# A change to a kernel

A Trainium2 kernel in Tile. Each change is traced through the code before it is run; then its result is given, and at the end why.

## The inputs

From the reference program:

~~~python
kernel_name = 'mk_sandwich_d1_jaxref_r4_263028'
_drawn_inputs = setup_inputs
def setup_inputs(seed: int=0):
    np.random.seed(seed)
    _w = jnp.asarray
    def _L0_attn_setup():
        import jax, jax.numpy as jnp
        import numpy as np
        B, S, DM = (2, 512, 512)
        H, KVH, HD = (16, 4, 128)
        REP = H // KVH
        ROPE_BASE = 10000.0
        EPS = 1e-06
        def _rope_tables(seq_len, dim):
            inv_freq = 1.0 / ROPE_BASE ** (jnp.arange(0, dim, 2, dtype=jnp.float32) / dim)
            t = jnp.arange(seq_len, dtype=jnp.float32)
            freqs = jnp.outer(t, inv_freq)
            emb = jnp.concatenate([freqs, freqs], -1)
            return (jnp.cos(emb), jnp.sin(emb))
        def _rotate_half(x):
            d = x.shape[-1] // 2
            return jnp.concatenate([-x[..., d:], x[..., :d]], axis=-1)
        key = jax.random.key(seed)
        k0, k1, k2, k3, k4 = jax.random.split(key, 5)
        w = lambda k, o, i: jax.random.normal(k, (o, i), jnp.float32) * (1.0 / np.sqrt(i))
        return {'x': jax.random.normal(k0, (B, S, DM), jnp.float32), 'Wq': w(k1, H * HD, DM), 'Wk': w(k2, KVH * HD, DM), 'Wv': w(k3, KVH * HD, DM), 'Wo': w(k4, DM, H * HD)}
    _L0_attn_in = _L0_attn_setup()
    def _L0_ffn_setup():
        import jax, jax.numpy as jnp
        import numpy as np
        def _sparsify_2to4(h):
            B, S, I = h.shape
            g = h.reshape(B, S, I // 4, 4)
            a = jnp.abs(g)
            _, idx = jax.lax.top_k(a, 2)
            pos = jnp.arange(4)
            mask = (pos == idx[..., 0:1]) | (pos == idx[..., 1:2])
            return (g * mask.astype(g.dtype)).reshape(B, S, I)
        key = jax.random.key(seed)
        k1, k2, k3, k4 = jax.random.split(key, 4)
        B, S, H, I = (4, 512, 512, 2048)
        x = jax.random.normal(k1, (B, S, H), dtype=jnp.float32)
        w_gate = jax.random.normal(k2, (H, I), dtype=jnp.float32) / np.sqrt(H)
        w_up = jax.random.normal(k3, (H, I), dtype=jnp.float32) / np.sqrt(H)
        w_down = jax.random.normal(k4, (I, H), dtype=jnp.float32) / np.sqrt(I)
        return {'x': x, 'w_gate': w_gate, 'w_up': w_up, 'w_down': w_down}
    _L0_ffn_in = _L0_ffn_setup()
    _d = {'L0_attn_x': _L0_attn_in['x'], 'L0_attn_Wq': _L0_attn_in['Wq'], 'L0_attn_Wk': _L0_attn_in['Wk'], 'L0_attn_Wv': _L0_attn_in['Wv'], 'L0_attn_Wo': _L0_attn_in['Wo'], 'L0_ffn_w_gate': _L0_ffn_in['w_gate'], 'L0_ffn_w_up': _L0_ffn_in['w_up'], 'L0_ffn_w_down': _L0_ffn_in['w_down']}
    _x0 = _d['L0_attn_x']
    _d['L0_attn_x'] = jax.random.normal(jax.random.fold_in(jax.random.key(seed), 1), (2, 1024, 512), dtype=_x0.dtype)
    del _x0
    return _d
def setup_inputs(seed=0):
    import zlib
    import numpy as np
    out = dict(_drawn_inputs(seed))
    spreads = {}
    factors = {}
    for name, (base, spread) in spreads.items():
        noise = np.random.default_rng([zlib.crc32(name.encode()), seed]).standard_normal(out[name].shape)
        drawn = base * np.exp(spread * noise) if base else spread * noise
        out[name] = jnp.asarray(drawn.astype(out[name].dtype))
    for name, factor in factors.items():
        out[name] = (out[name] * factor).astype(out[name].dtype)
    return out
~~~

## The kernel

This version passes the check below. Parts that the changes do not touch are left out, as marked.

~~~python
from contextlib import ExitStack
from functools import partial
import concourse.bass as bass
import concourse.tile as tile
from concourse import mybir
from concourse._compat import with_exitstack
from concourse.masks import make_identity
F32 = mybir.dt.float32
BF16 = mybir.dt.bfloat16
AF = mybir.ActivationFunctionType
ALU = mybir.AluOpType
PSUM = bass.MemoryType.PSUM
P = 128
B, S, DM = 2, 1024, 512
H, KVH, HD = 16, 4, 128
REP = H // KVH
DFF = 2048
NIC = DM // P
NC = S // P
NT = B * NC
NJB = DFF // 512
NM = NT // 4
LN_EPS = 1e-5
DEN_EPS = 1e-6
FACTORS = {1: (0, 0), 2: (1, 1), 3: (4, 2), 4: (2, 6), 5: (6, 3), 6: (3, 4), 7: (5, 5)}
@with_exitstack
def kernel_body(
# ... lines 28 to 30 left out
    wq: bass.AP,
    wk: bass.AP,
    wv: bass.AP,
    wo: bass.AP,
    w_gate: bass.AP,
    w_up: bass.AP,
    w_down: bass.AP,
    rope: bass.AP,
    out: bass.AP,
):
    nc = tc.nc
# ... lines 42 to 47 stand in the diff
    nc.gpsimd.memset(causal, 1.0)
    nc.gpsimd.affine_select(
        out=causal,
        in_=causal,
        compare_op=ALU.is_ge,
        fill=0.0,
        base=0,
# ... lines 55 to 62 stand in the diff
    ]
    d_dram = dram.tile([P, 7, NJB, 512], F32, name="d_dram")
    wkv_dram = dram.tile([P, 7, 2, 256], F32, name="wkv_dram")
    wq_dram = dram.tile([P, 7, 2, 512], F32, name="wq_dram")
    wo_dram = dram.tile([P, 7, 4, 256], F32, name="wo_dram")
    xf_dram = [dram.tile([P, 7, 2, P], F32, name=f"xf{c}") for c in range(NC)]
    qb_dram, ob_dram = (
        [[dram.tile([P, 4 * P], F32, name=f"{of}{k}{i}") for i in range(4)] for k in range(2)]
        for of in ("qb", "ob")
    )
    y_dram = [dram.tile([P, B, DM], F32, name=f"y{c}") for c in range(NC)]
# ... lines 74 to 92 stand in the diff
            return t[:, 0 : shape[1] * shape[2]].rearrange("p (h d) -> p h d", d=shape[2])
        def keep(b, name):
            t = keeps.tile(shape, F32, tag="keep", name=name)
            nc.scalar.copy(t, b)
            return t
        b = bank("cb")
        product(b, 1, True)
        s1 = keep(b, "u1")
        yield
        a = bank("ca")
        product(a, 2, True)
        nc.vector.tensor_tensor(c11, s1, a, ALU.add)
        yield
# ... lines 106 to 123 stand in the diff
        while live:
            live = [r for r in live if next(r, live) is not live]
    pool = {}
    half = [P, 2, 256]
    def place(m, tt):
        return tt // 2, 2 * m + tt % 2
    def combinations(t, b11, b12, b21, b22, engine=None):
        nc.vector.tensor_tensor(t[:, 0], b12, b11, ALU.subtract)
        nc.vector.tensor_tensor(t[:, 1], b22, t[:, 0], ALU.subtract)
        nc.vector.tensor_tensor(t[:, 2], b21, t[:, 1], ALU.subtract)
        (engine or nc.gpsimd).tensor_tensor(b12, b22, b12, ALU.subtract)
        return [b11, b21, b22, t[:, 0], t[:, 1], b12, t[:, 2]]
    def load_x2(m):
        xts = []
        for c in range(2 * m, 2 * m + 2):
            t = pool["fx"].tile([P, B, DM], F32, tag="fx", name="fx")
            nc.sync.dma_start(out=t, in_=x2_dram[c])
            xts.append(t)
        return [xts[tt % 2][:, tt // 2, :] for tt in range(4)]
    def ffn_normalize(xts):
        xns = []
        for tt in range(4):
            mean, rs = layernorm_scale(xts[tt], "f")
            xn = pool["ln"].tile([P, NIC, P], F32, tag="ln", name="fxn")
            normalize(xn.rearrange("p c d -> p (c d)"), xts[tt], mean, rs)
            xns.append(xn)
        return xns
    def ffn_input(xns, psum, tag, engine=None):
        xnT = pool["xs"].tile([P, NIC, 4 * P], F32, tag="fxnT", name="fxnT")
        for tt in range(4):
            pt = psum.tile([P, NIC, P], F32, tag=tag, name="psx")
            for j in range(NIC):
                nc.tensor.transpose(pt[:, j, :], xns[tt][:, j, :], ident)
            nc.scalar.copy(xnT[:, :, tt * P : (tt + 1) * P], pt)
            yield
        t = pool["xs"].tile([P, 3, 2, 256], F32, tag="fxt", name="fxt")
        yield combinations(
            t,
            xnT[:, 0:2, 0:256],
            xnT[:, 0:2, 256:512],
            xnT[:, 2:4, 0:256],
            xnT[:, 2:4, 256:512],
            engine,
        )
    def load_gu(weights, i):
        w = pool["ring"].tile([P, 2, 2, P], F32, tag="gu", name="wgu")
        of = weights[:, FACTORS[i][0], :]
        nc.sync.dma_start(out=w.rearrange("p k j c -> p (k j c)"), in_=of)
        return w
    def project_ffn(load, xf):
        def product(bank, i, start):
            xi = FACTORS[i][1]
            w = load(i)
            for j in range(2):
                for k in range(2):
                    nc.tensor.matmul(
# ... lines 180 to 184 left out
                        skip_group_check=True,
                    )
        return product
    def gate(xf, jb, s, psum, load=None):
        def done(g21):
            nc.scalar.activation(s[:, 1::2, 0:256], g21, AF.Silu)
        yield from strassen(
            (psum, pool["keeps"]),
            half,
            project_ffn(load or partial(load_gu, gu_dram[jb][0]), xf),
            s[:, 0::2, 0:256],
            s[:, 0::2, 256:512],
            s[:, 1::2, 256:512],
            done,
        )
        nc.scalar.activation(s[:, 1::2, 256:512], s[:, 1::2, 256:512], AF.Silu)
        nc.scalar.activation(s[:, 0::2, :], s[:, 0::2, :], AF.Silu)
    def up(xf, jb, s, h, psum):
        def done(u21):
            nc.vector.tensor_tensor(h[:, 1::2, 0:256], s[:, 1::2, 0:256], u21, ALU.mult)
        yield from strassen(
# ... lines 206 to 211 left out
            done,
# ... lines 213 to 215 left out
    def hidden(xf, jb, s=None):
        h = pool["h"].tile([P, 4, 512], F32, tag="h", name="h")
        if s is None:
            s = new_s("s")
            together(gate(xf, jb, s, pool["ps"]), up(xf, jb, s, h, pool["ps"]))
        else:
            together(up(xf, jb, s, h, pool["ps"]))
# ... lines 223 to 230 left out
        nc.vector.tensor_tensor(
            g0, a[:, 0:1, :].broadcast_to([P, 3, 512]), a[:, 1:4, :], ALU.is_ge
        )
        g1 = pool["m"].tile([P, 2, 512], BF16, tag="g1", name="g1")
        nc.vector.tensor_tensor(
            g1, a[:, 1:2, :].broadcast_to([P, 2, 512]), a[:, 2:4, :], ALU.is_ge
# ... lines 237 to 240 left out
        nc.vector.tensor_tensor(n[:, 0, :], g0[:, 0, :], g0[:, 1, :], ALU.add)
        nc.vector.tensor_tensor(n[:, 0, :], n[:, 0, :], g0[:, 2, :], ALU.add)
        nc.vector.tensor_tensor(n[:, 1, :], g1[:, 0, :], g0[:, 0, :], ALU.subtract)
        nc.vector.tensor_tensor(n[:, 1, :], n[:, 1, :], g1[:, 1, :], ALU.add)
        nc.vector.tensor_tensor(n[:, 2, :], g2, g0[:, 1, :], ALU.subtract)
        nc.vector.tensor_tensor(n[:, 2, :], n[:, 2, :], g1[:, 0, :], ALU.subtract)
        nc.vector.tensor_tensor(n[:, 3, :], g2, g1[:, 1, :], ALU.add)
        nc.vector.tensor_tensor(n[:, 3, :], n[:, 3, :], g0[:, 2, :], ALU.add)
        kept = ((2.0, ALU.is_ge), (1.0, ALU.is_ge), (0.0, ALU.is_ge), (1.0, ALU.is_le))
        for r, (count, op) in enumerate(kept):
            nc.vector.scalar_tensor_tensor(
                h[:, r, :], n[:, r, :], count, h[:, r, :], op, ALU.mult
            )
        t = pool["h"].tile([P, 3, 2, 256], F32, tag="ht", name="ht")
# ... lines 255 to 276 stand in the diff
                (pool["ps"], pool["keeps"]),
                half,
                product,
                y[:, 0:2, 0:256],
# ... lines 281 to 295 stand in the diff
    rctx = ctx.enter_context(ExitStack())
    def left(name, bufs, **more):
        return actx.enter_context(
            tc.tile_pool(name=name, bufs=bufs, reuse_waits="tile", **more)
        )
    def right(name, bufs):
        return rctx.enter_context(
            tc.tile_pool(name=name, bufs=bufs, side="right", reuse_waits="tile")
        )
    wo_pool = left("a_wo", 1)
    xp = left("a_x", 2)
    kv = left("a_kv", 2)
    qp = left("a_q", 2)
    ap_ = left("a_o", 1)
    stp = left("a_state", 2)
    ps_mm = left("ps_mm", 4, space=PSUM)
    ps_tr = left("ps_tr", 1, space=PSUM)
# ... lines 313 to 316 left out
    ln = right("a_ln", 2)
    rawp = right("a_raw", 2)
    def load_x(c):
        t = xp.tile([P, B, DM], F32, tag="x", name="x")
        nc.sync.dma_start(out=t, in_=x[:, c * P : (c + 1) * P, :].rearrange("b p d -> p b d"))
        return t
    def rows(w, first, blocks, col, width):
        return w[first * P : (first + blocks) * P, col : col + width].rearrange(
            "(k p) o -> p k o", p=P
        )
    def kv_quarter(gp, i, k):
        return rows((wk, wv)[i], 2 * k, 2, gp * 256, 256)
    def q_quarter(gp, i, k):
        return rows(wq, 2 * k, 2, (2 * gp + i) * 512, 512)
    def o_quarter(gp, i, k):
        return rows(wo, (2 * gp + k) * 4, 4, i * 256, 256)
    def new_factors(name, blocks, width):
        return (wo_pool if name == "wo" else wp).tile([P, 7, blocks, width], F32, tag=name, name=name)
    def sums(t, engine):
# ... lines 336 to 343 stand in the diff
            yield
# ... lines 345 to 361 stand in the diff
        for to, of in src(q):
            nc.sync.dma_start(out=to, in_=of)
        return view(q), dst
    def prepare(units):
        loaded = prepare_load(*units[0])
        written = None
        yield
        for n in range(len(units)):
            (a11, a12, a21, a22), dst = loaded
            if written:
                written()
            for k, a in enumerate((a11, a12, a22)):
                nc.sync.dma_start(out=dst(k), in_=a)
            yield
            if n + 1 < len(units):
                loaded = prepare_load(*units[n + 1])
            nc.gpsimd.tensor_tensor(a22, a21, a22, ALU.add)
            nc.gpsimd.tensor_tensor(a21, a11, a21, ALU.subtract)
            yield
            nc.gpsimd.tensor_tensor(a11, a22, a11, ALU.subtract)
            nc.gpsimd.tensor_tensor(a12, a12, a11, ALU.subtract)
            def written(dst=dst, sums=(a11, a12, a21, a22)):
                for k, a in enumerate(sums):
                    nc.sync.dma_start(out=dst(3 + k), in_=a)
            yield
        written()
    def whole(of):
        return lambda q: [(q, of)]
    def quarters(quarter, part):
        def src(q):
            for n, (i, k) in enumerate(((0, 0), (0, 1), (1, 0), (1, 1))):
                of = quarter(1, i, k)[:, part]
                yield q[:, n, :].rearrange("p (k c) -> p k c", c=of.shape[2]), of
        return src
# ... lines 396 to 405 left out
    def into_d(jb):
# ... lines 407 to 411 left out
    def prepare_all():
        yield from sums(wo_sb, nc.gpsimd)
        units = []
        for quarter, t, parts in (
            (kv_quarter, wkv_dram, (slice(0, 2),)),
            (q_quarter, wq_dram, (slice(0, 1), slice(1, 2))),
            (o_quarter, wo_dram, (slice(0, 2), slice(2, 4))),
        ):
            for part in parts:
                units.append((quarters(quarter, part), view_quarters, part_of(t, part)))
        for jb in range(NJB):
            for i, w in enumerate((w_gate, w_up)):
                units.append((whole(columns(w, jb)), view_gu, into_gu(gu_dram[jb][i])))
        for jb in range(NJB):
            of = w_down[jb * 512 : (jb + 1) * 512, :].rearrange("(p r) o -> p r o", r=4)
            units.append((whole(of), view_d, into_d(jb)))
        yield from prepare(units)
    preparing = prepare_all()
    def transposed(src):
        t = ps_tr.tile([P, 4, P], F32, tag="tr", name="pst")
# ... lines 432 to 435 left out
        t = qp.tile([P, 4, REP, 32], F32, tag="blocks", name="blocks", bufs=4)
# ... lines 437 to 451 left out
    def by_block(t):
        return t.rearrange("p h (u t) -> p h u t", t=32)
    xf = {}
    def step_normalize(n):
        xns = []
        for b in range(B):
            mean, rs = layernorm_scale(xt[n][:, b, :], "a")
            normalize(xt[n][:, b, :], xt[n][:, b, :], mean, rs)
            xns.append(xt[n][:, b, :].rearrange("p (c d) -> p c d", c=NIC))
        return xns
    def step_input(n, xns, batches=range(B)):
        if 0 in batches:
            xf[n] = ln.tile([P, 7, 2, P], F32, tag="xf", name="xf")
        t = xf[n]
        for b in batches:
            pt = transposed(xns[b])
            if b == 0:
                nc.scalar.copy(t[:, 0:2].rearrange("p q k d -> p (q k) d"), pt)
            else:
                nc.vector.tensor_tensor(t[:, 3], pt[:, 0:2, :], t[:, 0], ALU.subtract)
                nc.scalar.copy(t[:, 2], pt[:, 2:4, :])
        if 1 in batches:
            nc.vector.tensor_tensor(t[:, 4], t[:, 2], t[:, 3], ALU.subtract)
            nc.vector.tensor_tensor(t[:, 5], t[:, 4], t[:, 0], ALU.subtract)
            nc.vector.tensor_tensor(t[:, 6], t[:, 1], t[:, 4], ALU.subtract)
            nc.sync.dma_start(out=xf_dram[n], in_=t)
    def step_input_again(n):
        t = ln.tile([P, 7, 2, P], F32, tag="xf", name="xf")
        nc.sync.dma_start(out=t, in_=xf_dram[n - NC])
        xf[n] = t
    def project(w, x_):
        def product(bank, i, start):
            wi, xi = FACTORS[i]
            for k in range(2):
                nc.tensor.matmul(
                    bank.rearrange("p h d -> p (h d)"),
                    x_[:, xi, k, :],
                    w[:, wi, k, :],
                    start=(start and k == 0),
                    stop=(k == 1),
                    skip_group_check=True,
                )
# ... lines 494 to 503 stand in the diff
            u.rearrange("p h (t d) -> p (h t) d", t=2),
            src.rearrange("p h (t d) -> p (h t) d", t=2),
            cos,
            ALU.mult,
        )
        nc.vector.tensor_tensor(
            r.rearrange("p h (t d) -> p h t d", t=2),
            src.rearrange("p h (t d) -> p h t d", t=2)[:, :, ::-1, :],
            sin,
            ALU.mult,
        )
        nc.gpsimd.tensor_tensor(u, u, r, ALU.add)
        nc.scalar.activation(r, u, AF.Relu, scale=-1.0)
        nc.scalar.activation(r, r, AF.Exp, scale=-1.0)
        nc.vector.scalar_tensor_tensor(dst, u, 0.0, r, ALU.max, ALU.add)
# ... lines 519 to 525 stand in the diff
        v1[n] = v
        yield from strassen_a(
            256,
            project(weights[n // NC][0], xf[n]),
            raw[:, 0:2, :],
            raw[:, 2:4, :],
            v[:, 2:4, 0:HD],
# ... lines 533 to 550 stand in the diff
            project(weights[n // NC][1], xf[n]),
            raw[0],
            raw[2],
            raw[1],
            lambda t: feature(2, t),
        )
        for i, _ in enumerate(run):
            if i == 1:
                feature(0, raw[0])
            elif i == 4:
                feature(1, raw[1])
            elif i == 6:
                feature(3, raw[2])
            yield
    state = {}
    qT, am, o, blocks, landed = {}, {}, {}, {}, {}
    def q_store(n, i):
        store_blocks(q_blocks.pop((n, i)), qb_dram[n % 2][i])
# ... lines 569 to 575 stand in the diff
        b, j = GROUPS[i]
        sc = ps_sc.tile([P, REP, P], F32, tag="sc", name="sc")
        nc.tensor.matmul(
            sc.rearrange("p h t -> p (h t)"),
            kT[n][:, 2 * b + j, :],
            qT[n, i].rearrange("p h t -> p (h t)"),
            start=True,
            stop=True,
        )
        t = qp.tile([P, REP, P], F32, tag="am", name="am")
        nc.vector.tensor_tensor(
            t, sc, causal.unsqueeze(1).broadcast_to([P, REP, P]), ALU.mult
        )
        am[n, i] = t
    def attend(n, i):
        b, j = GROUPS[i]
        c = n % NC
        v = v1[n][:, 2 * b + j, :]
        nm = ps_nm.tile([P, 2, 512], F32, tag="nm", name="nm")
        nmv = nm[:, :, 0 : 2 * (HD + 1)].rearrange("p i (j d) -> p i j d", j=2)
        q, a = qT.pop((n, i)), am.pop((n, i))
        for h in range(REP):
            dst = nmv[:, h // 2, h % 2, :]
            if c > 0:
                nc.tensor.matmul(dst, q[:, h, :], state[b, j], start=True, stop=False)
            nc.tensor.matmul(dst, a[:, h, :], v, start=(c == 0), stop=True)
        if c < NC - 1:
            ds = nm[:, 0, 2 * (HD + 1) : 3 * (HD + 1)]
            nc.tensor.matmul(ds, kf[n][:, 2 * b + j, :], v, start=True, stop=True)
        den = small.tile([P, 2, 2], F32, tag="den", name="den")
        nc.vector.tensor_scalar_add(den, nmv[:, :, :, HD], DEN_EPS)
        nc.vector.reciprocal(den, den)
        t = qp.tile([P, REP, HD], F32, tag="o", name="o", bufs=1)
        for h in range(REP):
            nc.scalar.activation(
                t[:, h, :],
                nmv[:, h // 2, h % 2, 0:HD],
# ... lines 613 to 615 left out
        if n + 1 < STEPS:
            blocks[n, i] = turned(t)
        else:
            o[n, i] = t
        if c < NC - 1:
            new = stp.tile([P, HD + 1], F32, tag=f"s{b}{j}", name="state")
            if c == 0:
                nc.scalar.copy(new, ds)
            else:
                nc.vector.tensor_tensor(new, ds, state[b, j], ALU.add)
# ... lines 626 to 632 stand in the diff
        of[n, place] = t
        return t
    def o_store(n, i):
        store_blocks(blocks.pop((n, i)), ob_dram[n % 2][i])
    def o_load(n, i):
        landed["o", n, i] = load_blocks(ob_dram[n % 2][i])
    def o_copy(n, i, t=None):
        t = landed.pop(("o", n, i)) if t is None else t
        if i < 3:
# ... lines 642 to 653 stand in the diff
        gp, c = n // NC, n % NC
        w = weights[gp][2]
        def product(bank, i, start):
            wi, xi = FACTORS[i]
            for k in range(4):
                nc.tensor.matmul(
                    bank.rearrange("p h d -> p (h d)"),
                    of[n, xi][:, k, :],
                    w[:, wi, k, :],
                    start=(start and k == 0),
                    stop=(k == 3),
                    skip_group_check=True,
                )
        y = ap_.tile([P, B, DM], F32, tag="y", name="y", bufs=2)
        if gp == 1:
            part = ap_.tile([P, B, DM], F32, tag="part", name="ypart")
            nc.sync.dma_start(out=part, in_=y_dram[c])
            xr = load_x(c)
        yield from strassen_a(
            256,
            product,
            heads(y[:, 0, 0:256]),
            heads(y[:, 1, 0:256]),
            heads(y[:, 1, 256:512]),
            lambda t: nc.scalar.copy(heads(y[:, 0, 256:512]), t),
        )
        if gp == 0:
            later.append(lambda: nc.sync.dma_start(out=y_dram[c], in_=y))
            return
        for b in range(B):
# ... lines 684 to 698 stand in the diff
    def finish(g):
# ... lines 700 to 706 stand in the diff
        xts = load_x2(0)
        loaded = [
            {i: load_gu(gu_dram[jb][0], i) for i in (1, 2, 6, 5, 7, 4, 3)} for jb in range(2)
        ]
        return xts, loaded, ffn_normalize(xts)
    with tc.manual_schedule(
        engines={mybir.EngineType.PE, mybir.EngineType.Pool, mybir.EngineType.SP}
# ... lines 714 to 870 stand in the diff
            tc.tile_pool(name=f"f_{name}", bufs=bufs, reuse_waits="tile", **more)
        )
    late("wd", 3)
    late("h", 4)
    late("m", 1)
    late("y", 1)
    late("ps", 8, space=PSUM)
    for m in range(NM):
        hf = [hidden(xf, jb, gates.pop(0) if gates else None) for jb in range(NJB)]
# ... lines 880 to 888 stand in the diff
    import numpy as _np
    import concourse.bacc as _bacc
    import concourse.tile as _tile
    from concourse import mybir as _mybir
    from concourse.bass_utils import run_bass_kernel_spmd as _run
    given = {name: _np.asarray(a) for name, a in inputs.items()}
    def grouped(w):
        return w.reshape(DM, NJB, P, 4).transpose(0, 1, 3, 2).reshape(DM, DFF)
    inv_freq = _np.float32(1.0) / _np.float32(10000.0) ** (
        _np.arange(0, HD, 2, dtype=_np.float32) / _np.float32(HD)
    )
    freqs = _np.outer(_np.arange(S, dtype=_np.float32), inv_freq)
    cos, sin = _np.cos(freqs), _np.sin(freqs)
    laid_out = {
        "x": given["L0_attn_x"],
        "wq": given["L0_attn_Wq"].T,
        "wk": given["L0_attn_Wk"].T,
        "wv": given["L0_attn_Wv"].T,
        "wo": given["L0_attn_Wo"].T,
# ... lines 908 to 910 left out
        "rope": _np.stack([cos, -sin, sin], axis=1),
# ... lines 912 to 914 left out
    for name, a in laid_out.items():
        a = _np.ascontiguousarray(a)
        arrays[f"in_{name}_dram"] = a
        args.append(
            nc.dram_tensor(
                f"in_{name}_dram", a.shape, _mybir.dt.from_np(a.dtype), kind="ExternalInput"
            ).ap()
        )
    args.append(
        nc.dram_tensor("out_0_dram", (B, S, DM), _mybir.dt.float32, kind="ExternalOutput").ap()
# ... lines 925 to 929 left out
~~~

## The check

Each version is built for the chip and then run in the instruction-level simulator with its race detector on. The run must end, and the outputs must be finite and agree with the reference within bounds. A version can fail by a data race, a semaphore race, a deadlock, NaN or inf, wrong values, a read of memory that it has not written, or a refusal by the build. The simulator fills memory that was never written with NaN and refuses most reads of bytes that still belong to an earlier tile. Tile gives a tile its slot at its first write; tiles of one tag take their slots in the order in which the code first writes them, while other ready work may be reordered; a deadlock over slots is found when the kernel is built. The race detector takes semaphore waits and drains, with what follows from them, as order. Queue order serves between TensorE's matmuls and transposes, except in the row-tile case below; on another engine it does not order a compute instruction's write after an earlier compute instruction's read, whatever the distance. It also counts as data races, when nothing orders them, two engines on one PSUM bank and 32-partition quadrant, reads included; two matmuls from different row tiles of one tiling mode into one bank and quadrant; and two Pool instructions in which different Q7 cores both read or both write the same 16 partitions, the cores being counted from each operand's start partition. A wait on an engine's compute instruction covers its earlier compute instructions. Most reads of SBUF or PSUM bytes last written under another tensor's name are refused, padding included.

## Change 1, to the kernel above

~~~diff
--- before.py
+++ after.py
@@ -42,6 +42,8 @@
     const = ctx.enter_context(tc.tile_pool(name="const", bufs=1))
     small = ctx.enter_context(tc.tile_pool(name="small", bufs=3))
     dram = ctx.enter_context(tc.tile_pool(name="dram", bufs=1, space=bass.MemoryType.DRAM))
+    eps = const.tile([P, 1], F32, name="eps")
+    nc.gpsimd.memset(eps, LN_EPS)
     ident = const.tile([P, P], F32, name="ident")
     make_identity(nc, ident)
     causal = const.tile([P, P], F32, name="causal")
@@ -55,8 +57,6 @@
         pattern=[[1, P]],
         channel_multiplier=-1,
     )
-    eps = const.tile([P, 1], F32, name="eps")
-    nc.gpsimd.memset(eps, LN_EPS)
     gu_dram = [
         [dram.tile([P, 7, 512], F32, name=f"gs{jb}"), dram.tile([P, 7, 512], F32, name=f"us{jb}")]
         for jb in range(NJB)
@@ -74,19 +74,24 @@
     x2_dram = [dram.tile([P, B, DM], F32, name=f"x2_{c}") for c in range(NC)]
     def columns(w, j):
         return w[:, j * 512 : (j + 1) * 512].rearrange("(c p) o -> p c o", p=P)
-    def layernorm_scale(src, tag):
-        st = small.tile([P, nc.vector.BN_STATS_DIM], F32, tag=f"st{tag}", name="st")
-        nc.vector.bn_stats(st, src)
+    def layernorm_stats(src, tag):
+        st = small.tile([P, 2, nc.vector.BN_STATS_DIM], F32, tag=f"st{tag}", name="st")
+        nc.vector.bn_stats(st[:, 0, :], src)
+        return st
+    def layernorm_scale(src, tag, st=None):
+        if st is None:
+            st = layernorm_stats(src, tag)[:, 0:1, :]
+        else:
+            nc.vector.bn_stats(st[:, 1, :], src)
         mv = small.tile([P, nc.vector.BN_AGGR_DIM], F32, tag=f"mv{tag}", name="mv")
         nc.vector.bn_aggr(mv, st)
-        sd = small.tile([P, 1], F32, tag=f"sd{tag}", name="sd")
-        nc.scalar.activation(sd, mv[:, 1:2], AF.Sqrt, bias=eps)
         rs = small.tile([P, 1], F32, tag=f"rs{tag}", name="rs")
-        nc.vector.reciprocal(rs, sd)
+        nc.scalar.activation(rs, mv[:, 1:2], AF.Sqrt, bias=eps)
+        nc.vector.reciprocal(rs, rs)
         return mv[:, 0:1], rs
     def normalize(dst, src, mean, rs):
         nc.vector.tensor_scalar(dst, src, mean, rs, ALU.subtract, ALU.mult)
-    def strassen(pools, shape, product, c11, c12, c22, done):
+    def strassen(pools, shape, product, c11, c12, c22, done, split=False):
         psum, keeps = pools
         def bank(name):
             t = psum.tile([P, 512], F32, tag="mm", name=name)
@@ -106,18 +111,22 @@
         product(b, 6, False)
         s2 = keep(b, "u2")
         yield
-        e = bank("ce")
+        rows = range(shape[1]) if split else [slice(0, shape[1])]
+        es = [bank("ce")[:, r] for r in rows]
+        e = es if split else es[0]
         product(e, 5, True)
         yield
         product(b, 7, False)
         s3 = keep(b, "u3")
-        nc.vector.tensor_tensor(c22, s3, e, ALU.add)
+        for r, er in zip(rows, es):
+            nc.vector.tensor_tensor(c22[:, r], s3[:, r], er, ALU.add)
         yield
         product(b, 4, False)
         done(b)
         yield
         product(e, 3, False)
-        nc.vector.tensor_tensor(c12, s2, e, ALU.add)
+        for r, er in zip(rows, es):
+            nc.vector.tensor_tensor(c12[:, r], s2[:, r], er, ALU.add)
         yield
     def together(*runs):
         live = list(runs)
@@ -255,22 +264,25 @@
         return combinations(
             t, h[:, 0:2, 0:256], h[:, 0:2, 256:512], h[:, 2:4, 0:256], h[:, 2:4, 256:512]
         )
-    def down(hf):
+    def down(hf, last):
         def product(bank, i, start):
             wi, hi = FACTORS[i]
             w = pool["wd"].tile([P, NJB, 2, 256], F32, tag="wd", name="wd")
             nc.sync.dma_start(out=w.rearrange("p b k c -> p b (k c)"), in_=d_dram[:, wi])
-            for jb in range(NJB):
-                for j in range(2):
-                    for k in range(2):
-                        nc.tensor.matmul(
-                            bank[:, j, :],
-                            hf[jb][hi][:, k, j * P : (j + 1) * P],
-                            w[:, jb, k, :],
-                            start=(start and jb == 0 and j == 0 and k == 0),
-                            stop=(jb == NJB - 1 and j == 1 and k == 1),
-                            skip_group_check=True,
-                        )
+            split = isinstance(bank, list)
+            blocks = [(jb, j) for jb in range(NJB) for j in range(2)]
+            if split:
+                blocks.sort(key=lambda block: block[1])
+            for jb, j in blocks:
+                for k in range(2):
+                    nc.tensor.matmul(
+                        bank[j] if split else bank[:, j, :],
+                        hf[jb][hi][:, k, j * P : (j + 1) * P],
+                        w[:, jb, k, :],
+                        start=(start and jb == 0 and k == 0 and (split or j == 0)),
+                        stop=(jb == NJB - 1 and (split or j == 1) and k == 1),
+                        skip_group_check=True,
+                    )
         y = pool["y"].tile([P, 4, DM], F32, tag="y", name="y")
         together(
             strassen(
@@ -281,15 +293,19 @@
                 y[:, 2:4, 0:256],
                 y[:, 2:4, 256:512],
                 lambda t: nc.scalar.copy(y[:, 0:2, 256:512], t),
+                last,
             )
         )
         return y
-    def ffn_output(m, tt, xt_, y):
+    def ffn_output(m, tt, xt_, y, last):
         b, c = place(m, tt)
-        mean, rs = layernorm_scale(y, "y")
+        if last:
+            mean, rs = layernorm_scale(y[:, 0:256], "y", layernorm_stats(y[:, 256:512], "y"))
+        else:
+            mean, rs = layernorm_scale(y, "y")
         yn = pool["ln"].tile([P, DM], F32, tag="ln", name="fyn")
         normalize(yn, y, mean, rs)
-        nc.gpsimd.tensor_tensor(yn, xt_, yn, ALU.add)
+        (nc.vector if last else nc.gpsimd).tensor_tensor(yn, xt_, yn, ALU.add)
         nc.sync.dma_start(out=out[b, c * P : (c + 1) * P, :], in_=yn)
     STEPS = 2 * NC
     actx = ctx.enter_context(ExitStack())
@@ -336,8 +352,8 @@
         a11, a12, a22, s2, s4, s3, s1 = (t[:, i] for i in range(7))
         for o, i0, i1, op in (
             (s1, s3, a22, ALU.add),
+            (s2, s1, a11, ALU.subtract),
             (s3, a11, s3, ALU.subtract),
-            (s2, s1, a11, ALU.subtract),
             (s4, a12, s2, ALU.subtract),
         ):
             engine.tensor_tensor(o, i0, i1, op)
@@ -345,17 +361,23 @@
     def load_quarters(t, quarter, engines):
         for n, (place, i, k) in enumerate(((0, 0, 0), (1, 0, 1), (5, 1, 0), (2, 1, 1))):
             engines[n % len(engines)].dma_start(out=t[:, place], in_=quarter(0, i, k))
-    xt = {0: load_x(0)}
+    def load_rope(n):
+        t = rawp.tile([P, 3, HD // 2], F32, tag="rope", name="rope")
+        c = n % NC
+        nc.sync.dma_start(out=t, in_=rope[c * P : (c + 1) * P])
+        rope_sb[n] = t
+    xt, rope_sb = {}, {}
+    xt[0] = xp.tile([P, B, DM], F32, tag="x", name="x")
+    for b, engine in enumerate((nc.sync, nc.scalar)):
+        engine.dma_start(out=xt[0][:, b, :], in_=x[b, 0:P, :])
     wkv_sb = new_factors("wkv", 2, 256)
     load_quarters(wkv_sb, kv_quarter, (nc.scalar, nc.sync))
     wq_sb = new_factors("wq", 2, 512)
-    load_quarters(wq_sb, q_quarter, (nc.scalar, nc.sync))
-    rope_sb = rawp.tile([P, NC, 3, HD // 2], F32, name="rope_sb", bufs=1)
-    nc.scalar.dma_start(out=rope_sb, in_=rope.rearrange("(c p) t d -> p c t d", p=P))
-    xt[1] = load_x(1)
+    load_quarters(wq_sb, q_quarter, (nc.sync, nc.scalar))
+    load_rope(0)
+    root = const.tile([P, 1], F32, name="root")
+    nc.scalar.activation(root, eps, AF.Sqrt)
     wo_sb = new_factors("wo", 4, 256)
-    load_quarters(wo_sb, o_quarter, (nc.sync,))
-    xt[2] = load_x(2)
     weights = {0: (wkv_sb, wq_sb, wo_sb)}
     def prepare_load(src, view, dst):
         q = prep.tile([P, 4, 512], F32, tag="q", name="wraw")
@@ -494,10 +516,10 @@
         return product
     def strassen_a(width, product, c11, c12, c22, done):
         return strassen((ps_mm, qp), [P, width // HD, HD], product, c11, c12, c22, done)
-    def features(src, c, dst):
+    def features(src, n, dst):
         half = HD // 2
-        cos = rope_sb[:, c, 0, :].unsqueeze(1).broadcast_to([P, 8, half])
-        sin = rope_sb[:, c, 1:3, :].unsqueeze(1).broadcast_to([P, 4, 2, half])
+        cos = rope_sb[n][:, 0, :].unsqueeze(1).broadcast_to([P, 8, half])
+        sin = rope_sb[n][:, 1:3, :].unsqueeze(1).broadcast_to([P, 4, 2, half])
         u = rawp.tile([P, 4, HD], F32, tag="u", name="u")
         r = rawp.tile([P, 4, HD], F32, tag="r", name="r")
         nc.vector.tensor_tensor(
@@ -519,7 +541,6 @@
     kf, kT, v1, q_blocks = {}, {}, {}, {}
     GROUPS = ((0, 0), (1, 1), (0, 1), (1, 0))
     def kv_products(n):
-        c = n % NC
         raw = rawp.tile([P, 4, HD], F32, tag="raw", name="kraw", bufs=4)
         v = kv.tile([P, 4, HD + 1], F32, tag="v1", name="v1")
         nc.gpsimd.memset(v[:, :, HD : HD + 1], 1.0)
@@ -533,18 +554,17 @@
             lambda t: nc.scalar.copy(v[:, 0:2, 0:HD], t),
         )
         f = kv.tile([P, 4, HD], F32, tag="kf", name="kf")
-        features(raw, c, f)
+        features(raw, n, f)
         kf[n] = f
     def k_transposed(n):
         t = kv.tile([P, 4, P], F32, tag="kT", name="kT")
         nc.scalar.copy(t, transposed(kf[n]))
         kT[n] = t
     def q_products(n):
-        c = n % NC
         raw = [rawp.tile([P, REP, HD], F32, tag="raw", name="qraw", bufs=4) for _ in range(3)]
         def feature(i, src):
             f = qp.tile([P, REP, HD], F32, tag="qf", name="qf", bufs=1)
-            features(src, c, f)
+            features(src, n, f)
             q_blocks[n, i] = turned(f)
         run = strassen_a(
             512,
@@ -569,7 +589,7 @@
     def q_load(n, i):
         landed["q", n, i] = load_blocks(qb_dram[n % 2][i])
     def q_copy(n, i):
-        t = qp.tile([P, REP, P], F32, tag="qT", name="qT")
+        t = qp.tile([P, REP, P], F32, tag="qT", name="qT", bufs=3)
         nc.scalar.copy(by_block(t), landed.pop(("q", n, i)))
         qT[n, i] = t
     def scores(n, i):
@@ -626,7 +646,7 @@
             state[b, j] = new
     def heads(t):
         return t.rearrange("p (h d) -> p h d", d=HD)
-    later = []
+    later, last = [], []
     of = {}
     def factor(n, place, bufs):
         t = ap_.tile([P, REP, P], F32, tag=f"of{place}", name="of", bufs=bufs)
@@ -642,12 +662,15 @@
             place = (0, 2, 1)[i]
             nc.scalar.copy(by_block(factor(n, place, 1 if place == 1 else 2)), t)
         else:
-            t1, t2, t3, t4 = (factor(n, 3 + k, 1) for k in range(4))
-            nc.vector.tensor_tensor(by_block(t1), t, by_block(of[n, 0]), ALU.subtract)
-            nc.vector.tensor_tensor(t2, of[n, 2], t1, ALU.subtract)
-            t3_engine = nc.gpsimd if n + 1 < STEPS else nc.vector
-            t3_engine.tensor_tensor(t3, t2, of[n, 0], ALU.subtract)
-            nc.vector.tensor_tensor(t4, of[n, 1], t2, ALU.subtract)
+            nc.vector.tensor_tensor(
+                by_block(factor(n, 3, 1)), t, by_block(of[n, 0]), ALU.subtract
+            )
+    def o_sums(n):
+        t2, t3, t4 = (factor(n, 4 + k, 1) for k in range(3))
+        nc.vector.tensor_tensor(t2, of[n, 2], of[n, 3], ALU.subtract)
+        t3_engine = nc.gpsimd if n + 1 < STEPS else nc.vector
+        t3_engine.tensor_tensor(t3, t2, of[n, 0], ALU.subtract)
+        nc.vector.tensor_tensor(t4, of[n, 1], t2, ALU.subtract)
     def o_transposed(n, i):
         o_copy(n, i, by_block(transposed(o.pop((n, i)))))
     def o_products(n):
@@ -684,15 +707,20 @@
             nc.gpsimd.tensor_tensor(y[:, b, :], y[:, b, :], part[:, b, :], ALU.add)
             mean, rs = layernorm_scale(y[:, b, :], "o")
             normalize(y[:, b, :], y[:, b, :], mean, rs)
-            nc.gpsimd.tensor_tensor(xr[:, b, :], xr[:, b, :], y[:, b, :], ALU.add)
-        later.append(lambda: nc.sync.dma_start(out=x2_dram[c], in_=xr))
+        def residual():
+            for b in range(B):
+                nc.gpsimd.tensor_tensor(xr[:, b, :], xr[:, b, :], y[:, b, :], ALU.add)
+            last.append(lambda: nc.sync.dma_start(out=x2_dram[c], in_=xr))
+        later.append(residual)
     def load_pass(place, name, blocks, width, of_):
         t = new_factors(name, blocks, width)
-        for f in range(7):
-            nc.sync.dma_start(out=t[:, f], in_=of_[:, f])
         w = list(weights.get(1, (None,) * 3))
         w[place] = t
         weights[1] = tuple(w)
+        for i in (1, 2, 6, 5, 7, 4, 3):
+            f = FACTORS[i][0]
+            nc.sync.dma_start(out=t[:, f], in_=of_[:, f])
+            yield
     def run(g, times):
         for _ in range(times):
             next(g, None)
@@ -700,7 +728,7 @@
         for _ in g:
             pass
     def begin_ffn():
-        for name, bufs in (("ring", 16), ("fx", 4), ("ln", 4), ("xs", 1), ("keeps", 4), ("s", 2)):
+        for name, bufs in (("ring", 15), ("fx", 4), ("ln", 4), ("xs", 1), ("keeps", 4), ("s", 2)):
             pool[name] = ctx.enter_context(
                 tc.tile_pool(name=f"f_{name}", bufs=bufs, side="right", reuse_waits="tile")
             )
@@ -714,157 +742,168 @@
     ):
         with tc.manual_schedule(engines={mybir.EngineType.DVE}):
             xns = step_normalize(0)
-            finish(sums(wkv_sb, nc.vector))
+            finish(sums(wkv_sb, nc.gpsimd))
             step_input(0, xns)
-            finish(sums(wq_sb, nc.vector))
+        xt[1] = load_x(1)
+        load_rope(1)
+        load_quarters(wo_sb, o_quarter, (nc.sync,))
+        xt[2] = load_x(2)
+        wq_sums = sums(wq_sb, nc.gpsimd)
+        run(wq_sums, 2)
         finish(kv_products(0))
+        finish(wq_sums)
         qpr = q_products(0)
         xns = step_normalize(1)
         run(qpr, 5)
+        q_store(0, 0)
         step_input(1, xns)
         finish(qpr)
-        kvp = kv_products(1)
-        run(kvp, 5)
         k_transposed(0)
-        finish(kvp)
-        for i in range(4):
-            q_store(0, i)
-        for i in range(2):
-            q_load(0, i)
+        q_store(0, 1)
+        q_load(0, 0)
+        q_store(0, 2)
+        q_load(0, 1)
+        q_store(0, 3)
+        qpr = q_products(1)
+        run(qpr, 4)
         q_copy(0, 0)
-        qpr = q_products(1)
-        run(qpr, 2)
+        q_load(0, 2)
         scores(0, 0)
-        none = iter(())
+        q_copy(0, 1)
+        finish(qpr)
+        opr = wo_loads = iter(())
         for n in range(STEPS):
             more = n + 1 < STEPS
-            opr = o_products(n - 1) if n > 0 else none
             def first(i):
-                next(preparing, None)
                 if i == 1:
                     while later:
-                        later.pop()()
-                if i < 3:
-                    q_copy(n, i + 1)
+                        later.pop(0)()
+                if i == 2:
+                    while last:
+                        last.pop(0)()
+                if i < 2:
+                    q_copy(n, i + 2)
                 elif more:
-                    q_copy(n + 1, 0)
+                    q_copy(n + 1, i - 2)
+                if i > 0 and not more:
+                    o_transposed(n, i - 1)
+                if i < 2 and n > 0:
+                    o_copy(n - 1, i + 2)
+                elif i > 1 and more:
+                    o_copy(n, i - 2)
                 if i == 2 and more:
-                    q_store(n + 1, 1)
-                if i == 3 and more:
                     q_store(n + 1, 3)
-                if not more:
-                    if i > 0:
-                        o_transposed(n, i - 1)
-                elif i > 1:
-                    o_load(n, i - 2)
-                if i < 2 and n > 0:
-                    o_load(n - 1, i + 2)
-            def second(i):
-                if more and i > 1:
-                    o_copy(n, i - 2)
-                elif i < 2 and n > 0:
-                    o_copy(n - 1, i + 2)
-                if i < 2:
-                    q_load(n, i + 2)
-                elif more:
-                    q_load(n + 1, i - 2)
-                if more and i in (1, 2):
-                    q_store(n + 1, (0, 2)[i - 1])
-                if more and i > 0:
+                if i > 0 and more:
                     o_store(n, i - 1)
                 elif i == 0 and n > 0:
                     o_store(n - 1, 3)
+                if i == 0:
+                    q_load(n, 3)
+                elif more:
+                    q_load(n + 1, i - 1)
+                if i > 0 and more:
+                    o_load(n, i - 1)
+                elif i == 0 and n > 0:
+                    o_load(n - 1, 3)
+                if i == 2 and n + 2 < STEPS:
+                    load_rope(n + 2)
+                next(preparing, None)
+            def second(i):
+                for k in ((0,), (1, 2), (), ())[i] if more else ():
+                    q_store(n + 1, k)
                 attend(n, i)
                 if i < 3:
                     scores(n, i + 1)
                 elif more:
                     scores(n + 1, 0)
-            if n + 3 < NC:
-                xt[n + 3] = load_x(n + 3)
-            if n == 0:
-                first(0)
-                run(qpr, 1)
-                second(0)
-                run(qpr, 1)
-                first(1)
-                run(qpr, 1)
-                xns = step_normalize(2)
-                second(1)
-                finish(qpr)
-                first(2)
-                k_transposed(1)
-                second(2)
-                step_input(2, xns, [0])
-                first(3)
-                step_input(2, xns, [1])
-                second(3)
-                continue
             if not more:
                 break
-            kvp = kv_products(n + 1)
-            qpr = q_products(n + 1)
+            if 0 < n and n + 2 < NC:
+                xt[n + 2] = load_x(n + 2)
+            if n > 0:
+                qpr = q_products(n + 1)
             first(0)
-            run(kvp, 5)
-            second(0)
-            finish(kvp)
-            if n + 1 == NC - 1:
-                load_pass(0, "wkv", 2, 256, wkv_dram)
-            run(qpr, 2)
-            first(1)
-            run(qpr, 3)
+            if n > 0:
+                run(qpr, 2)
             if n + 2 < NC:
                 xns = step_normalize(n + 2)
+            if n > 0:
+                run(qpr, 2)
+            run(wo_loads, 2)
+            second(0)
+            opr = o_products(n - 1) if n > 0 else opr
+            first(1)
+            finish(qpr)
+            wq_loads = wkv_loads = iter(())
+            if n + 2 == NC:
+                wq_loads = load_pass(1, "wq", 2, 512, wq_dram)
+            kvp = kv_products(n + 1)
+            run(kvp, 3)
+            run(wq_loads, 2)
+            run(wo_loads, 3)
             second(1)
-            finish(qpr)
-            if n + 1 == NC - 1:
-                load_pass(1, "wq", 2, 512, wq_dram)
             first(2)
-            k_transposed(n + 1)
-            if NC <= n + 2 < STEPS:
-                step_input_again(n + 2)
-            run(opr, 2)
+            finish(kvp)
+            if n + 2 == NC:
+                wkv_loads = load_pass(0, "wkv", 2, 256, wkv_dram)
+            if n > 0:
+                o_sums(n - 1)
             if n + 2 < NC:
                 step_input(n + 2, xns, [0])
-            second(2)
-            run(opr, 3)
-            if n + 2 == STEPS:
+            elif n + 2 < STEPS:
+                step_input_again(n + 2)
+            else:
                 finish(preparing)
                 rctx.close()
                 xts, loaded, xns = begin_ffn()
+                parts = ffn_input(xns, ps_mm, "mm", nc.vector)
+            run(opr, 2)
+            run(wq_loads, 2)
+            run(wkv_loads, 3)
+            second(2)
             first(3)
+            run(wq_loads, 2)
+            run(wkv_loads, 2)
+            run(opr, 1)
+            k_transposed(n + 1)
+            run(opr, 2)
             if n + 2 < NC:
                 step_input(n + 2, xns, [1])
+            elif n + 2 == STEPS:
+                run(parts, 1)
+            run(opr, 1)
+            run(wq_loads, 1)
+            run(wkv_loads, 2)
             second(3)
             finish(opr)
             if n == NC:
-                load_pass(2, "wo", 4, 256, wo_dram)
-        parts = ffn_input(xns, ps_tr, "tr", nc.vector)
+                wo_loads = load_pass(2, "wo", 4, 256, wo_dram)
+                run(wo_loads, 2)
+        run(parts, 3)
+        xf = next(parts)
         gates = [new_s("s") for _ in range(2)]
+        early = [gate(xf, jb, gates[jb], ps_mm, loaded[jb].get) for jb in range(2)]
         first(0)
-        next(parts)
         second(0)
-        next(parts)
+        run(early[0], 4)
+        opr = o_products(n - 1)
         first(1)
-        next(parts)
+        finish(early[0])
         second(1)
-        next(parts)
-        xf = next(parts)
-        early = [gate(xf, jb, gates[jb], ps_mm, loaded[jb].get) for jb in range(2)]
-        run(opr, 3)
         first(2)
-        run(opr, 3)
+        o_sums(n - 1)
+        run(opr, 4)
         second(2)
+        first(3)
         finish(opr)
-        run(early[0], 4)
-        first(3)
-        finish(early[0])
         second(3)
         run(early[1], 4)
         o_transposed(n, 3)
+        o_sums(n)
         finish(early[1])
         finish(o_products(n))
-        while later:
-            later.pop()()
+        while later or last:
+            (later or last).pop(0)()
     actx.close()
     def late(name, bufs, **more):
         pool[name] = ctx.enter_context(
@@ -880,9 +919,10 @@
         if m + 1 < NM:
             xts_next = load_x2(m + 1)
             *_, xf = ffn_input(ffn_normalize(xts_next), pool["ps"], "mm")
-        y = down(hf)
+        end = m + 1 == NM
+        y = down(hf, end)
         for tt in range(4):
-            ffn_output(m, tt, xts[tt], y[:, tt, :])
+            ffn_output(m, tt, xts[tt], y[:, tt, :], end and tt >= 2)
         if m + 1 < NM:
             xts = xts_next
 def kernel(**inputs):
~~~

### Trace

1. Hunks in order.
- `eps` is filled before `ident`.
- `layernorm_scale` gains a two-slot `st`, and `rs` replaces `sd`.
- `strassen` gains `split`, with two "ce" banks and row-wise sums. `down` and `ffn_output` gain `last`.
- `sums` is reordered.
- The rope becomes a per-step tile with tag "rope", and the first x load is split over two queues. The "wo", `xt[1]` and `xt[2]` loads move, and `root` is added.
- `features` is indexed by n, and `qT` gets 3 slots.
- `o_copy` is split, giving `o_sums`. `residual` and the list `last` are added.
- `load_pass` becomes a generator, and ring goes from 16 to 15.
- The whole schedule of steps is rewritten.

2. `sums`. `s1 = s3 + a22`, then `s2 = s1 - a11`, then `s3 = a11 - s3`. Does the moved line read an overwritten value? s2 reads only s1 and a11, and s3 still holds a21 when it is replaced in place. The values are the same.

3. LayerNorm. The plain path writes `st[:, 0, :]` and aggregates `[:, 0:1, :]`, so slot 1 is never read unwritten. The last path writes slot 1 from `y[:, 0:256]` and slot 0 from `y[:, 256:512]`. The counts are equal and both slots are written before `bn_aggr(mv, st)`. The square root and reciprocal on `rs` are elementwise over one [P,1] tile, and Tile orders ACT before DVE.

4. Split banks. `es` holds `bank("ce")[:, 0]` and a second tile's `[:, 1]`, each [P,256]. In `product`, the sorted blocks give (0..3, j=0) and then (0..3, j=1). `start` holds at jb=0, k=0 for each j, so each bank is cleared exactly once. By the Trainium skill's PSUM page, a `first_mm` clears the whole bank over the quadrants written. Here every j has its own bank, so neither clears the other's partial sum. Product 3 follows with start False and accumulates on set bits. The `b` and `a` banks are not lists and keep one start at j=0. Banks needed: b plus two e, or a with b, under 8 slots. The shapes `c22[:, r]`, `s3[:, r]` and `er` are all [P,256]. In the unsplit case the slice is full and `rearrange` still sees contiguous data.

5. Could interleaved Strassen runs exhaust "keep" in `qp` (2 slots by default)? s2 lives from step 3 to step 7, and s3 takes the other slot in step 5, so a second run inside would need a third. At a middle n: qpr takes 2+2 steps and is finished before kvp starts. kvp takes 3 steps and is finished before opr. opr takes 2, 1, 2, 1 and then finish. At the tail: early[0] 4, finish; opr 4, finish; early[1] 4, finish; then `o_products(15)`. None overlap, and the early runs use `pool["keeps"]`. In `ps_mm` at most b, e and one `psx` are live (n=14), which is 3 of 4.

6. q flow. Block 0 is made in step 2 of qpr, and `second(0)` stores it after 4 steps. Blocks 1 and 2 are stored in `second(1)` after `finish(qpr)`, and block 3 in `first(2)`. Loads of (n+1,0), (n+1,1), (n+1,2) come in `first(1)`, `first(2)`, `first(3)`, and (n+1,3) in `first(0)` of the next step. Each load follows its store. Copies (n,2), (n,3), (n+1,0), (n+1,1) each come one `first` after their load. Before the loop, (0,0) and (0,1) are loaded and copied and (0,2) is loaded, so `first(0)` finds it. The live qT tiles at `first(0)` are 0, 1, 2: three slots suffice, since `attend` pops one before the next copy.

7. o flow. `attend(n,i)` makes the block, `first(i+1)` stores and loads it, and the following `first` copies it: `o_copy(n,0)` in `first(2)`, (n,1) in `first(3)`, (n,2) and (n,3) in the next step. `o_sums(n-1)` comes after (n-1,3) and before `run(opr, 2)`. Place 0 and place 2 of step n are written while opr reads n-1, and both have 2 slots. Places 1 and 3 are written after the previous `finish(opr)`.

8. Last step, n=15. `o_transposed(15,0)` takes place 0's second slot before `o_copy(14,3)` reads `of[14,0]`, which holds. Is place 1, with one slot, free when `first(3)` copies (15,2)? Its readers are `o_sums(14)` and product 2, both issued by `run(opr, 4)`. Place 3 is rewritten after `finish(opr)`. The "o" tile has one slot, and each `o_transposed` precedes the next `attend`.

9. "blocks" has 4 slots. After `finish(qpr)` q1, q2, q3 are live, and after `second(1)` q3 and o1. It fits. The body of `load_blocks` is left out. Two landed tiles are live now where the old steady state had one, though the old preamble also loaded two ahead of a copy. In written order both are copied before the next two loads.

10. Rope. "rope" in `rawp` has 2 slots. `load_rope(n+2)` in `first(2)` replaces rope n, last read by `kv_products(n)` one step earlier. Rope n+1 stays for kvp. Step 15's rope comes at n=13, before `rctx.close()`.

11. Loads of weights. At n=6 wq runs 2+2+2+1 = 7 and wkv 3+2+2 = 7, each started after the last reader of the old tile. wo runs 2 at n=8, then 2+3 at n=9, before `o_products(8)`. `preparing` gives 4 steps per n. The wo sums take the four of n=0, ahead of `o_products(0)`. wq_dram is complete after 15 steps against 26 taken by then.

12. x tiles, two slots. `xt[2]` waits for `xt[0]`, read only in step 0's preparation. `xt[n+2]` waits for `xt[n]`, already transposed. `xr` of step n-1 is stored in `first(2)` of n+1, before the next `load_x` in opr. `last` is filled in `first(1)` and drained in `first(2)`, and the final `while later or last` empties both. x2_dram[0] and [1] are stored by n=11, before `begin_ffn` at n=14.

13. Closing the right pools at n=14: q_products(15) and kv_products(15) are finished, `finish(preparing)` precedes it, and opr uses only left pools. `parts` yields 1+3, then `next(parts)` returns the combinations. Fourteen `wgu` tiles fit in ring 15.

14. Space. qT adds 2048 bytes and ring gives back 2048; the rope shrinks from 6144 to 1536; `root` is tiny. The total cannot be formed from the printed lines.

15. Weighing. No fault was found. The riskiest new access is place 1's single slot at n=15, closed by `run(opr, 4)` before `first(3)`. What remains is slot room in the unprinted `load_blocks` and a few bytes of space. The forecast is a pass.

Verdict before the run: it passes the check (chance of passing: 88 in 100).

### Result

The version passed the check. It also gave the right result on a Trainium2 chip.

## Why change 1 passed

A near version deadlocked:

~~~text
DeadlockException: Deadlock detected!
Tile u3_521 (needed by I-522, InstTensorCopy from kernel.py::98) is waiting for a slot of tag 'keep' of pool 'a_q' (bufs=2); all of that tag's slots are held by u2_426, u2_458.
If the tiles on a line above must be live at the same time, raise bufs= for their tag or give some of them another tag.
  line 963, in kernel: with _tile.TileContext(nc) as tc:
~~~

From that version to this one:

~~~diff
--- before.py
+++ after.py
@@ -43,4 +43,6 @@
     small = ctx.enter_context(tc.tile_pool(name="small", bufs=3))
     dram = ctx.enter_context(tc.tile_pool(name="dram", bufs=1, space=bass.MemoryType.DRAM))
+    eps = const.tile([P, 1], F32, name="eps")
+    nc.gpsimd.memset(eps, LN_EPS)
     ident = const.tile([P, P], F32, name="ident")
     make_identity(nc, ident)
@@ -85,5 +87,6 @@
         nc.vector.bn_aggr(mv, st)
         rs = small.tile([P, 1], F32, tag=f"rs{tag}", name="rs")
-        nc.vector.tensor_scalar(rs, mv[:, 1:2], LN_EPS, -0.5, ALU.add, ALU.pow)
+        nc.scalar.activation(rs, mv[:, 1:2], AF.Sqrt, bias=eps)
+        nc.vector.reciprocal(rs, rs)
         return mv[:, 0:1], rs
     def normalize(dst, src, mean, rs):
@@ -373,4 +376,6 @@
     load_quarters(wq_sb, q_quarter, (nc.sync, nc.scalar))
     load_rope(0)
+    root = const.tile([P, 1], F32, name="root")
+    nc.scalar.activation(root, eps, AF.Sqrt)
     wo_sb = new_factors("wo", 4, 256)
     weights = {0: (wkv_sb, wq_sb, wo_sb)}
@@ -766,6 +771,5 @@
         scores(0, 0)
         q_copy(0, 1)
-        kvp = kv_products(1)
-        run(kvp, 3)
+        finish(qpr)
         opr = wo_loads = iter(())
         for n in range(STEPS):
@@ -834,7 +838,6 @@
             if n + 2 == NC:
                 wq_loads = load_pass(1, "wq", 2, 512, wq_dram)
-            if n > 0:
-                kvp = kv_products(n + 1)
-                run(kvp, 3)
+            kvp = kv_products(n + 1)
+            run(kvp, 3)
             run(wq_loads, 2)
             run(wo_loads, 3)
~~~

The tightest spot is tag "keep" of pool `a_q`, which has two slots. One `strassen` run holds `s2` from its third step to its seventh (`c12` reads it). Its `s3` takes the other slot in step five. A second run from the same pool, paused while it holds its own `s2`, leaves no slot for that `s3`.

The near version did this before the loop. After `run(qpr, 4)` it called `kvp = kv_products(1)` and `run(kvp, 3)`, with `qpr` unfinished. The `finish(qpr)` in iteration 0 then asked for `u3_521`. The message shows both slots held by `u2_426` and `u2_458`, likely the q run's and the kv run's. The q run frees its `u2` only at its end, and the kv run's later steps come after `finish(qpr)` in the code. The deciding rule, from the statement of the check and the message, is that tiles of one tag are first written in code order within `bufs=2`.

This version puts `finish(qpr)` after `q_copy(0, 1)`. It also starts `kvp` in every iteration before the last, n=0 included, after that iteration's `finish(qpr)`. `finish(kvp)` precedes the first `run(opr, 2)`, and `finish(opr)` comes before the next iteration starts a run. The hunks on `eps`, `rs` and `root` have no part in that message.

The trace in hindsight. Step 5 decided it: it asked whether interleaved runs exhaust "keep" and counted that a second run inside "would need a third". It recounts correctly.



Two gaps remain. Step 5 lists a middle n and the tail, but not the preamble, where the near version left two runs paused, each holding a slot, before iteration 0. Step 9 passes over the same place: after the early `finish(qpr)` all four q blocks of step 1 are live, filling the four "blocks" slots until `second(0)` stores block 0 ahead of `attend(0, 0)`.

Steps 9 and 14 rested on unprinted lines. The pass settles slot room in `load_blocks` and total space, and the chip run gave the right result.

To carry over. When a change reorders generator-style runs that share a small tag, count the tiles each paused run still holds at every switch, the code before the loop and the first iteration included, and check that together with the next run's own tiles they fit in `bufs`, or that one run is finished before another from that pool starts.
